# A change to a kernel

A Trainium2 kernel in raw Bass. Each change is traced through the code before it is run; then its result is given, and at the end why.

## The kernel

This version passes the check below. Parts that the changes do not touch are left out, as marked.

~~~python
from contextlib import ExitStack
import concourse.bass as bass
from concourse import mybir
F32 = mybir.dt.float32
F32R = mybir.dt.float32r
BF16 = mybir.dt.bfloat16
I32 = mybir.dt.int32
ALU = mybir.AluOpType
ACT = mybir.ActivationFunctionType
AX_X = mybir.AxisListType.X
EPS = 1e-5
SLOPE = 0.2
MASKED = -(2.0 ** 100)
def graph_network(nc, x, adj, w_proj, w_att, b_att, attn_w, attn_b, W1, b1, W2, b2,
                  g1, beta1, g2, beta2, out):
    B, N, D = x.shape
    H, K2 = w_att.shape
    KH = K2 // 2
    L = attn_w.shape[0]
    F = W1.shape[2]
    P = N
    G = 4
    S = 2
    TURNS = B // (G * S)
    KD = D // P
    FT = F // P
    NG = G * N
    HW = KH + 2
    XW = D + 2
    assert P == 128 and NG == 512 and H * KH == D and KD == 2
    SLOTS = S * L
    Q = S * H + SLOTS
    def slot(l, s):
        return S * l + s
    with ExitStack() as ctx:
        def sb(name, shape, dt=F32):
            return ctx.enter_context(nc.sbuf_tensor(name, shape, dt))
        def sem(name):
            return ctx.enter_context(nc.semaphore(name))
        w1_hi, w1_lo = (sb(f"w1_{p}", [P, L, KD, F], F32R) for p in ("hi", "lo"))
        w2_hi, w2_lo = (sb(f"w2_{p}", [P, L, FT, D], F32R) for p in ("hi", "lo"))
        PW = D + 2 * H
        wp_hi, wp_lo = (sb(f"wp_{p}", [P, KD, PW], F32R) for p in ("hi", "lo"))
        attw = sb("attw", [P, L, 2 * D])
        gamma1 = sb("gamma1", [P, L, D])
        shift1 = sb("shift1", [P, L, D])
        gamma2 = sb("gamma2", [P, L, D])
        shift2 = sb("shift2", [P, L, D])
# ... lines 49 to 53 left out
        attb = sb("attb", [P, L])
# ... lines 55 to 60 left out
        dve_marks, pool_marks = (iter([slice(i, i + 1) for i in range(MARKS)]) for _ in range(2))
        x0 = sb("x0", [P, S, G, D])
        xs = sb("xs", [P, S, G, D])
        adj_in = sb("adj_in", [P, G, N], I32)
        edge0 = sb("edge0", [P, S, G, N], BF16)
        edge1 = sb("edge1", [P, S, G, N], BF16)
        xa_hi, xa_lo = (sb(f"xa_{p}", [P, G, XW], F32R) for p in ("hi", "lo"))
        nT_hi, nT_lo = (sb(f"nT_{p}", [P, KD, NG], F32R) for p in ("hi", "lo"))
        G_hi, G_lo = (sb(f"G_{p}", [P, FT * NG], F32R) for p in ("hi", "lo"))
        g_full = sb("g_full", [P, 2, NG])
        u = sb("u", [P, 2, NG])
        w = sb("w", [P, 2, NG])
        row_max = sb("row_max", [P, G])
        neg_z = sb("neg_z", [P, G])
        neg_top = sb("neg_top", [P, 2, G])
        src0 = sb("src0", [P, G, H])
        src1 = sb("src1", [P, G])
        dst1 = sb("dst1", [P, G])
        dst_row = sb("dst_row", [32 + H, P], F32R)
        recip0 = sb("recip0", [P, G, H])
        recip1 = sb("recip1", [P, G])
        NORMS = ("l0", "n1", "n2", "end")
# ... lines 83 to 86 left out
        Gh = G_hi[:, :].rearrange("p (f n) -> p f n", f=FT)
        Gl = G_lo[:, :].rearrange("p (f n) -> p f n", f=FT)
        pT0_hi = [Gh[:, i, :] for i in range(2)]
        pT0_lo = [Gl[:, i, :] for i in range(2)]
        xh_hi = G_hi[:, 2 * NG:2 * NG + G * H * HW].rearrange("p (g h c) -> p g h c", g=G, h=H)
        xh_lo = G_lo[:, 2 * NG:2 * NG + G * H * HW].rearrange("p (g h c) -> p g h c", g=G, h=H)
        dst_rows = G_hi[0:32 + H, 5 * NG:6 * NG]
        stage = [u, w]
        watt_b = xs[:, 0, 0:2, :].rearrange("p a b -> p (a b)")[:, 0:H * K2].rearrange("p (h k) -> p h k", h=H)
        prod = xs[:, 1, 0, :]
        wp_in = x0[:, 0, 0:KD, :]
        wsum = x0[:, 1, 0:KD, 0:2 * H]
        rows_in = xs[0:NB + 2 * NK, 1, 1, 0:P]
        b2_b = xs[:, 0, 0:L, :]
        bank = [ctx.enter_context(nc.psum_tensor(f"bank{i}", [P, 512], F32)) for i in range(8)]
        U0, U1, V0, V1, Z, T, R0, R1 = bank
        up_bank = [U0, U1]
        down_bank = [V0, V1]
        agg_bank = [R0, R1]
# ... lines 106 to 111 stand in the diff
        s_stage = [sem(f"stage_loaded{i}") for i in range(2)]
        s_made = sem("pool_consts_made")
        s_prep = sem("prep_step")
        s_cols_ps = sem("columns_turned")
# ... lines 116 to 135 left out
        s_u = sem("masked_ready")
        s_neg_z = sem("neg_z_ready")
        s_src = sem("source_added")
        s_leaky = sem("leaky_done")
# ... lines 140 to 142 left out
        s_pT_lo = sem("probsT_lo")
        s_head = sem("head_summed")
        s_agg = sem("agg_ready")
        s_recip = sem("recip_ready")
        s_scaled = sem("heads_scaled")
        s_sd = sem("src_dst_ready")
        s_dT = sem("dst_turned")
        s_dT_hi = sem("dstT_hi")
        s_dT_lo = sem("dstT_lo")
        s_xa_hi = sem("xa_hi")
        s_xa_lo = sem("xa_lo")
        s_nT = sem("nT_turned")
        s_nT_hi = sem("nT_hi")
        s_nT_lo = sem("nT_lo")
        s_up = sem("up_ready")
        s_g = sem("gelu_full")
        s_g_hi = sem("gelu_hi")
        s_g_lo = sem("gelu_lo")
        s_down = sem("down_ready")
        s_hb_step = sem("residual_scaled")
        s_hb = sem("residual_ready")
        s_aff_step = sem("x_scaled")
        s_aff = sem("x_ready")
        s_sum = {k: sem(f"{k}_sum") for k in NORMS}
# ... lines 167 to 170 left out
        s_norm = {k: sem(f"{k}_norm") for k in NORMS}
# ... lines 172 to 191 left out
        HF = FT // 2
# ... lines 193 to 195 left out
        def weight_dst(b, t1, t2):
            up, l, part = blocks[b]
# ... lines 198 to 201 left out
        def _(sp):
# ... lines 203 to 222 left out
            def store(it, s):
                g0 = it * (S * G) + s * G
                sp.wait_ge(s_norm["end"], it * (S * G) + (s + 1) * G)
# ... lines 226 to 232 left out
            with sp.Fori(0, TURNS - 1) as it:
                for s in range(S):
                    sp.wait_ge(s_sum["end"], it * (S * G) + (s + 1) * G)
# ... lines 236 to 247 left out
        def _(pool):
# ... lines 249 to 260 left out
            pool.memset(f32(xa_hi[:, :, D:D + 1]), 1.0).then_inc(s_made, 1)
            pool.memset(f32(xa_hi[:, :, D + 1:D + 2]), 0.0).then_inc(s_made, 1)
            pool.memset(f32(xa_lo[:, :, D:D + 2]), 0.0).then_inc(s_made, 1)
            pool.wait_ge(s_ready, 1)
            def masks(it, s):
# ... lines 266 to 270 left out
                pool.tensor_tensor(edge1[:, s, :, :], edge1[:, s, :, :],
                                   spread(ident[:, :].rearrange("p (o n) -> p o n", o=1), [P, G, N]),
                                   ALU.add).then_inc(s_self, 1)
# ... lines 274 to 276 left out
            def add_source(it, q, src):
                pool.wait_ge(s_u, it * Q + q + 1)
                if q >= 2:
                    pool.wait_ge(s_pT, it * Q + q - 1)
                b = q % 2
                pool.tensor_tensor(w[:, b, :].rearrange("p (g n) -> p g n", g=G),
                                   u[:, b, :].rearrange("p (g n) -> p g n", g=G),
                                   spread(src.rearrange("p (g o) -> p g o", o=1), [P, G, N]),
                                   ALU.add).then_inc(s_src, 1)
            def inverse_root(it, kind, per, n):
                pool.wait_ge(s_eps[kind], it * per + n + 1)
                pool.tensor_tensor(rstd[kind][:, :], vareps[kind][:, :], half_neg[:, :], ALU.pow)\
                    .then_inc(s_rstd[kind], 1)
            def residual(it, n):
                l, s = n // S, n % S
# ... lines 292 to 307 stand in the diff
                    for h in range(H):
                        add_source(it, s * H + h, src0[:, :, h])
                    inverse_root(it, "l0", S, s)
                add_source(it, S * H, src1[:, :])
                inverse_root(it, "n1", SLOTS, 0)
                for n in range(SLOTS):
                    if n:
                        inverse_root(it, "n2", SLOTS, n - 1)
# ... lines 316 to 324 stand in the diff
                inverse_root(it, "end", S, S - 1)
        @block.scalar
        def _(act):
            act.dma_start(wp_in, w_proj.rearrange("(k p) d -> p k d", p=P)).then_inc(s_wp, 16)
            act.dma_start(watt_b, all_partitions(w_att.rearrange("h k -> (h k)"), H * K2)
                          .rearrange("p (h k) -> p h k", h=H)).then_inc(s_wp, 16)
            for dst, src, n in ((attw, attn_w, L * 2 * D), (gamma1, g1, L * D), (shift1, beta1, L * D),
                                (gamma2, g2, L * D), (shift2, beta2, L * D)):
# ... lines 333 to 335 left out
            act.dma_start(attb[:, :], all_partitions(attn_b, L)).then_inc(s_consts, 16)
            act.wait_ge(s_prep, 4 * KD)
            act.dma_start(b2_b.rearrange("p l d -> p (l d)"), all_partitions(b2.rearrange("l d -> (l d)"), L * D))\
               .then_inc(s_consts, 16)
            for b, (up, l, part) in enumerate(blocks):
                act.wait_ge(s_stage[b % 2], 16 * (b // 2 + 1))
                if up:
                    act.wait_ge(s_cols, 1)
                    c = NB + l * KD + part
                    act.activation(weight_dst(b, w1_hi, w2_hi), stage_flat(b), ACT.Identity,
                                   scale=cols[:, c:c + 1]).then_inc(s_hi_done, 1)
# ... lines 347 to 349 left out
            def xT_hi(it, s):
                for k in range(KD):
                    act.wait_ge(s_xT, it * (S * KD) + s * KD + k + 1)
                    act.activation(nT_hi[:, k, :], [Z, T][k][:, :], ACT.Copy).then_inc(s_xT_hi, 1)
            def xh_parts(it, s):
                act.wait_ge(s_drow, it * S + s + 1)
                act.activation(dst_rows[0:H, :], U0[0:H, :], ACT.Copy).then_inc(s_drow_hi, 1)
                for g in range(G):
                    act.wait_ge(s_proj, it * (S * G) + s * G + g + 1)
                    act.activation(xh_hi[:, g, :, 0:KH],
                                   out0_bank[g][:, 0:D].rearrange("p (h c) -> p h c", h=H), ACT.Copy)\
                       .then_inc(s_xh_hi, 1)
            def exponential(it, q):
                act.wait_ge(s_leaky, it * Q + q + 1)
                b = q % 2
                for g in range(G):
                    c = slice(g * N, (g + 1) * N)
                    ins = act.activation(w[:, b, c], w[:, b, c], ACT.Exp, bias=neg_top[:, b, g:g + 1])
                ins.then_inc(s_p, 1)
            def probsT_hi(it, q):
                act.wait_ge(s_pT, it * Q + q + 1)
                heads = q < S * H
                act.activation(pT0_hi[q % 2] if heads else nT_hi[:, 0, :],
                               pT_bank[q % 2 if heads else 0][:, :], ACT.Copy).then_inc(s_pT_hi, 1)
            def dstT_hi(it, n):
                act.wait_ge(s_dT, it * SLOTS + n + 1)
                act.activation(dst_row[0:G, :], T[0:G, 0:P], ACT.Copy).then_inc(s_dT_hi, 1)
            def nT_hi_parts(it, n):
                for k in range(KD):
                    act.wait_ge(s_nT, it * (SLOTS * KD) + n * KD + k + 1)
                    act.activation(nT_hi[:, k, :], [Z, T][k][:, :], ACT.Copy).then_inc(s_nT_hi, 1)
            def xa_hi_parts(it, n):
                l, s = n // S, n % S
                src = x0 if l == 0 else xs
                if l == 0:
                    act.wait_ge(s_norm["l0"], it * (S * G) + (s + 1) * G)
                else:
                    act.wait_ge(s_aff, it * (SLOTS * G) + (n - S + 1) * G)
                if n:
                    act.wait_ge(s_agg, it * (SLOTS * G) + n * G)
# ... lines 390 to 397 stand in the diff
                for s in range(S):
                    xT_hi(it, s)
                    xh_parts(it, s)
                    for h in range(H + 1):
                        q = s * H + h
                        if h < H:
# ... lines 404 to 410 stand in the diff
                    for f in range(FT):
                        e = n * FT + f
                        act.wait_ge(s_up, it * (SLOTS * FT) + e + 1)
                        if e >= 2:
                            act.wait_ge(s_g_lo, it * (SLOTS * FT) + e - 1)
                        b = bias1[:, l * FT + f:l * FT + f + 1]
# ... lines 417 to 424 stand in the diff
            def split_matmul(dst, a_hi, a_lo, b_hi, b_lo, first, last):
                pe.matmul(dst, a_hi, b_hi, start=first, stop=False)
                pe.matmul(dst, a_hi, b_lo, start=False, stop=False)
                return pe.matmul(dst, a_lo, b_hi, start=False, stop=last)
# ... lines 429 to 431 left out
            pe.transpose(T[:, 0:nr], rows_in, ident[0:nr, 0:nr]).then_inc(s_cols_ps, 1)
            pe.wait_ge(s_cols, 1)
            done = 0
            for b, (up, l, part) in enumerate(blocks):
                if not up:
# ... lines 437 to 439 left out
                for f in range(FT):
                    mm = pe.matmul([Z, U0][part][:, l * FT + f:l * FT + f + 1],
                                   stage_flat(b)[:, f * P:(f + 1) * P], cols[:, c:c + 1], start=True, stop=True)
                mm.then_inc(s_bmm, 1)
# ... lines 444 to 449 left out
            def project(it, s):
                pe.wait_ge(s_x[s], it * 16 + 16)
                transposes_to([Z, T], x0[:, s, :, :], s_xT)
                pe.wait_ge(s_xT_lo, it * (S * KD) + (s + 1) * KD)
                for k in range(KD):
                    mm = split_matmul(U0[0:H, :], wp_hi[:, k, D + H:PW], wp_lo[:, k, D + H:PW],
                                      nT_hi[:, k, :], nT_lo[:, k, :], k == 0, k == KD - 1)
                mm.then_inc(s_drow, 1)
                if s == 0:
                    pe.wait_ge(s_sum["n2"], it * (SLOTS * G) + 1)
                for g in range(G):
                    if s:
                        pe.wait_ge(s_scaled, it * (S * G) + (s - 1) * G + g + 1)
                    c = slice(g * P, (g + 1) * P)
                    for k in range(KD):
                        mm = split_matmul(out0_bank[g][:, 0:D + H], nT_hi[:, k, c], nT_lo[:, k, c],
                                          wp_hi[:, k, 0:D + H], wp_lo[:, k, 0:D + H], k == 0, k == KD - 1)
                    mm.then_inc(s_proj, 1)
# ... lines 468 to 473 stand in the diff
                for g in range(G):
                    t = pe.transpose(dst[:, g * P:(g + 1) * P], w[:, q % 2, g * P:(g + 1) * P], ident[:, :])
                t.then_inc(s_pT, 1)
            def head_sum(it, s, h):
                q = s * H + h
                if h == 0:
                    pe.wait_ge(s_xh_lo, it * (S * G) + (s + 1) * G)
                pe.wait_ge(s_pT_lo, it * Q + q + 1)
                for g in range(G):
                    c = slice(g * P, (g + 1) * P)
# ... lines 484 to 502 stand in the diff
                    split_matmul(agg_bank[g % 2][:, 0:XW], nT_hi[:, 0, c], nT_lo[:, 0, c],
                                 xa_hi[:, g, :], xa_lo[:, g, :], True, True).then_inc(s_agg, 1)
# ... lines 505 to 570 stand in the diff
            def prep(ins):
                steps[0] += 1
                ins.then_inc(s_prep, 1)
                dve.wait_ge(s_prep, steps[0])
            dve.wait_ge(s_wp, 32)
            for k in range(KD):
                for side in range(2):
                    prep(dve.tensor_tensor(prod.rearrange("p (h c) -> p h c", h=H),
                                           wp_in[:, k, :].rearrange("p (h c) -> p h c", h=H),
                                           watt_b[:, :, side * KH:(side + 1) * KH], ALU.mult))
                    prep(dve.tensor_reduce(wsum[:, k, side * H:(side + 1) * H],
                                           prod.rearrange("p (h c) -> p h c", h=H), AX_X, ALU.add))
            for part, src in ((slice(0, D), wp_in), (slice(D, PW), wsum)):
# ... lines 584 to 586 left out
            dve.tensor_copy(cols[:, :], T[:, 0:NB + 2 * NK]).then_inc(s_cols, 1)
# ... lines 588 to 594 left out
            for b, (is_up, l, part) in enumerate(blocks):
                dve.wait_ge(s_hi_done, b + 1)
                hi, lo = weight_dst(b, w1_hi, w2_hi), weight_dst(b, w1_lo, w2_lo)
                if is_up:
                    n_up += 1
                    dve.wait_ge(s_bmm, n_up)
                    c = NB + l * KD + part
                    dve.scalar_tensor_tensor(lo, stage_flat(b), cols[:, c:c + 1], f32(hi),
                                             ALU.mult, ALU.subtract).then_inc(s_lo_done, 1)
                else:
                    dve.tensor_tensor(lo, stage_flat(b), f32(hi), ALU.subtract).then_inc(s_lo_done, 1)
            prep(dve.tensor_tensor(bias1_part[:, :], Z[:, 0:NB], cols[:, 0:NB], ALU.add))
# ... lines 607 to 612 stand in the diff
            dve.tensor_copy(recip1[:, 3:4], attb[:, 0:1]).then_inc(s_ready, 1)
            def low_part(dst, src, hi):
                return dve.tensor_tensor(dst, src, f32(hi), ALU.subtract)
            def xT_lo(it, s):
                for k in range(KD):
                    dve.wait_ge(s_xT_hi, it * (S * KD) + s * KD + k + 1)
                    low_part(nT_lo[:, k, :], [Z, T][k][:, :], nT_hi[:, k, :]).then_inc(s_xT_lo, 1)
            def xh_parts(it, s):
                dve.wait_ge(s_drow_hi, it * S + s + 1)
                if s == 0:
                    dve.memset(f32(xh_hi[:, :, :, KH:KH + 1]), 1.0)
                    dve.memset(f32(xh_hi[:, :, :, KH + 1:HW]), 0.0)
                    dve.memset(f32(xh_lo[:, :, :, KH:HW]), 0.0)
                low_part(dst_rows[32:32 + H, :], U0[0:H, :], dst_rows[0:H, :]).then_inc(s_drow_lo, 1)
                for g in range(G):
# ... lines 628 to 630 left out
                    dve.tensor_tensor(src0[:, g, :], out0_bank[g][:, D:D + H], batt[:, :], ALU.add)\
                       .then_inc(s_xh_lo, 1)
            def masked_scores(it, q, bank_, edge, src):
                b = q % 2
                if q >= 2:
                    dve.wait_ge(s_src, it * Q + q - 1)
                vector_waits(dve, s_z, it * Q + q + 1)
                for g in range(G):
                    ins = dve.tensor_tensor_reduce(
                        out=u[:, b, g * N:(g + 1) * N], in0=bank_[:, g * N:(g + 1) * N], in1=edge[:, g, :],
                        scale=1.0, scalar=-3.0e38, op0=ALU.add, op1=ALU.max, accum_out=row_max[:, g:g + 1])
                ins.then_inc(s_u, 1)
                dve.wait_ge(s_u, it * Q + q + 1)
                dve.scalar_tensor_tensor(neg_z[:, :], row_max[:, :], -1.0, src, ALU.mult, ALU.subtract)\
                   .then_inc(s_neg_z, 1)
                dve.wait_ge(s_neg_z, it * Q + q + 1)
                dve.scalar_tensor_tensor(neg_top[:, b, :], neg_z[:, :], SLOPE, neg_z[:, :], ALU.mult, ALU.min)
            def leaky(it, q):
                dve.wait_ge(s_src, it * Q + q + 1)
                dve.scalar_tensor_tensor(w[:, q % 2, :], w[:, q % 2, :], SLOPE, w[:, q % 2, :],
                                         ALU.mult, ALU.max).then_inc(s_leaky, 1)
            def probsT_lo(it, q):
                heads = q < S * H
                dve.wait_ge(s_pT_hi, it * Q + q + 1)
                low_part(pT0_lo[q % 2] if heads else nT_lo[:, 0, :], pT_bank[q % 2 if heads else 0][:, :],
                         pT0_hi[q % 2] if heads else nT_hi[:, 0, :]).then_inc(s_pT_lo, 1)
            def row_stats(it, kind, per, n, g, rows):
                e = it * (per * G) + n * G + g + (1 if kind == "n2" else 0)
                dve.wait_ge(s_sum[kind], e + 1)
                dve.bn_stats(stats[kind][:, g, :], rows).then_inc(s_stat[kind], 1)
            def mean_var(it, kind, per, n):
                for g in range(G):
                    if g == 0:
                        vector_waits(dve, s_stat[kind], it * (per * G) + (n + 1) * G)
                    ins = dve.bn_aggr(meanvar[kind][:, g, :], stats[kind][:, g, :])
                ins.then_inc(s_var[kind], 1)
                dve.wait_ge(s_var[kind], it * per + n + 1)
                dve.tensor_scalar(vareps[kind][:, :], meanvar[kind][:, :, 1], EPS, None, ALU.add)\
                   .then_inc(s_eps[kind], 1)
            def normalize(it, kind, per, n, g, dst, rows):
                if g == 0:
                    dve.wait_ge(s_rstd[kind], it * per + n + 1)
# ... lines 673 to 695 stand in the diff
                l, s = n // S, n % S
                rows = (x0 if l == 0 else xs)[:, s, g, :]
# ... lines 698 to 704 stand in the diff
                dve.tensor_tensor_reduce(out=junk, in0=rows, in1=attw[:, l, 0:D], scale=1.0,
                                         scalar=attb[:, l:l + 1], op0=ALU.mult, op1=ALU.add,
                                         accum_out=src1[:, g:g + 1])
                dve.tensor_tensor_reduce(out=junk2, in0=rows, in1=attw[:, l, D:2 * D], scale=1.0,
                                         scalar=0.0, op0=ALU.mult, op1=ALU.add,
                                         accum_out=dst1[:, g:g + 1]).then_inc(s_sd, 1)
            def xa_lo_parts(it, n):
                l, s = n // S, n % S
                dve.wait_ge(s_xa_hi, it * SLOTS + n + 1)
                low_part(xa_lo[:, :, 0:D], (x0 if l == 0 else xs)[:, s, :, :], xa_hi[:, :, 0:D]).then_inc(s_xa_lo, 1)
# ... lines 715 to 733 stand in the diff
                    low_part(nT_lo[:, k, :], [Z, T][k][:, :], nT_hi[:, k, :]).then_inc(s_nT_lo, 1)
            def feed_forward_sum(it, n, g):
                s = n % S
                dve.wait_ge(s_down, it * (SLOTS * G) + n * G + g + 1)
# ... lines 738 to 744 stand in the diff
            def end_sum(it, s, g):
                dve.wait_ge(s_aff, it * (SLOTS * G) + (SLOTS - S + s) * G + g + 1)
                dve.tensor_tensor(xs[:, s, g, :], xs[:, s, g, :], x0[:, s, g, :], ALU.add)\
                   .then_inc(s_sum["end"], 1)
                row_stats(it, "end", S, s, g, xs[:, s, g, :])
# ... lines 750 to 808 stand in the diff
                mean_var(it, "end", S, S - 1)
                end_norm(it, S - 1)
_INS = ['x', 'adj', 'L0_gnn_W_proj', 'L0_gnn_W_att', 'L0_gnn_b_att', 'L1_gnn_attn_w', 'L1_gnn_attn_b',
# ... lines 812 to 832 left out
~~~

## The check

Each version is built for the chip and then run in the instruction-level simulator with its race detector on. The run must end, and the outputs must be finite and agree with the reference within bounds. A version can fail by a data race, a semaphore race, a deadlock, NaN or inf, wrong values, a read of memory that it has not written, or a refusal by the build. The simulator fills memory that was never written with NaN and refuses most reads of bytes that still belong to an earlier tile.

## Change 1, to the kernel above

~~~diff
--- before.py
+++ after.py
@@ -106,6 +106,7 @@
         out0_bank = [R0, R1, V0, V1]
         z_bank = [Z, U0]
         pT_bank = [T, U1]
+        DST_AT, SCORES_AT = 4, 6
         s_rows = sem("rows_loaded")
         s_consts = sem("consts_loaded")
         s_wp = sem("proj_loaded")
@@ -292,16 +293,20 @@
                 pool.wait_ge(s_nT, it * (SLOTS * KD) + (n + 1) * KD)
                 for g in range(G):
                     pool.tensor_tensor(xs[:, s, g, :], xs[:, s, g, :], gamma1[:, l, :], ALU.mult).then_inc(s_hb_step, 1)
-                for g in range(G):
                     pool.wait_ge(s_hb_step, it * (SLOTS * G) + n * G + g + 1)
                     pool.tensor_tensor(xs[:, s, g, :], xs[:, s, g, :], shift1[:, l, :], ALU.add).then_inc(s_hb, 1)
             def affine(it, n):
                 l, s = n // S, n % S
                 for g in range(G):
-                    pool.wait_ge(s_norm["n2"], it * (SLOTS * G) + n * G + g + 1)
-                    pool.tensor_tensor(xs[:, s, g, :], xs[:, s, g, :], gamma2[:, l, :], ALU.mult).then_inc(s_aff_step, 1)
+                    if n + S < SLOTS:
+                        pool.wait_ge(s_sd, it * (SLOTS * G) + (n + S) * G + g + 1)
+                    else:
+                        pool.wait_ge(s_norm["n2"], it * (SLOTS * G) + n * G + g + 1)
+                    pool.tensor_tensor(xs[:, s, g, :], xs[:, s, g, :], gamma2[:, l, :], ALU.mult)\
+                        .then_inc(s_aff_step, 1)
                     pool.wait_ge(s_aff_step, it * (SLOTS * G) + n * G + g + 1)
-                    pool.tensor_tensor(xs[:, s, g, :], xs[:, s, g, :], shift2[:, l, :], ALU.add).then_inc(s_aff, 1)
+                    pool.tensor_tensor(xs[:, s, g, :], xs[:, s, g, :], shift2[:, l, :], ALU.add)\
+                        .then_inc(s_aff, 1)
             with pool.Fori(0, TURNS) as it:
                 for s in range(S):
                     masks(it, s)
@@ -316,9 +321,10 @@
                         affine(it, n - 1)
                         if n - 1 >= SLOTS - S:
                             inverse_root(it, "end", S, n - 1 - (SLOTS - S))
+                    if n + 1 < SLOTS:
+                        add_source(it, S * H + n + 1, src1[:, :])
                     residual(it, n)
                     if n + 1 < SLOTS:
-                        add_source(it, S * H + n + 1, src1[:, :])
                         inverse_root(it, "n1", SLOTS, n + 1)
                 inverse_root(it, "n2", SLOTS, SLOTS - 1)
                 affine(it, SLOTS - 1)
@@ -390,8 +396,8 @@
                 act.activation(xa_hi[:, :, 0:D], src[:, s, :, :], ACT.Copy).then_inc(s_xa_hi, 1)
             def attention(it, n):
                 q = S * H + n
-                dstT_hi(it, n)
                 exponential(it, q)
+                xa_hi_parts(it, n)
                 probsT_hi(it, q)
                 nT_hi_parts(it, n)
             with act.Fori(0, TURNS) as it:
@@ -404,7 +410,7 @@
                             exponential(it, q)
                         if h:
                             probsT_hi(it, q - 1)
-                xa_hi_parts(it, 0)
+                dstT_hi(it, 0)
                 attention(it, 0)
                 for n in range(SLOTS):
                     l = n // S
@@ -417,8 +423,9 @@
                         act.activation(g_full[:, f % 2, :], up_bank[f % 2][:, :], ACT.Gelu, bias=b)\
                            .then_inc(s_g, 1)
                         act.activation(Gh[:, f, :], up_bank[f % 2][:, :], ACT.Gelu, bias=b).then_inc(s_g_hi, 1)
+                        if n + 1 < SLOTS and f == DST_AT:
+                            dstT_hi(it, n + 1)
                     if n + 1 < SLOTS:
-                        xa_hi_parts(it, n + 1)
                         attention(it, n + 1)
         @block.tensor
         def _(pe):
@@ -468,6 +475,8 @@
             def head_scores(it, s, h):
                 if h == 0:
                     pe.wait_ge(s_drow_lo, it * S + s + 1)
+                if h >= 2:
+                    pe.wait_ge(s_u, it * Q + s * H + h - 1)
                 pe.matmul(z_bank[h % 2][:, :], sel[:, h, :], dst_rows, start=True, stop=True).then_inc(s_z, 1)
             def turn_probs(it, q, dst):
                 pe.wait_ge(s_p, it * Q + q + 1)
@@ -484,19 +493,21 @@
                     mm = split_matmul(out0_bank[g][:, h * HW:(h + 1) * HW], pT0_hi[h % 2][:, c], pT0_lo[h % 2][:, c],
                                       xh_hi[:, g, h, :], xh_lo[:, g, h, :], True, True)
                 mm.then_inc(s_head, 1)
-            def dst_scores(it, n):
+            def turn_dst(it, n):
                 pe.wait_ge(s_sd, it * (SLOTS * G) + (n + 1) * G)
                 pe.transpose(T[0:G, 0:P], dst1[:, :], ident[:, :]).then_inc(s_dT, 1)
+            def dst_scores(it, n):
                 pe.wait_ge(s_dT_lo, it * SLOTS + n + 1)
                 for g in range(G):
                     mm = pe.matmul(Z[:, g * P:(g + 1) * P], sel[0:32 + G, g, :], dst_row[0:32 + G, :],
                                    start=True, stop=True)
                 mm.then_inc(s_z, 1)
-            def aggregate(it, n):
+            def aggregate(it, n, graphs):
                 q = S * H + n
-                pe.wait_ge(s_xa_lo, it * SLOTS + n + 1)
-                pe.wait_ge(s_pT_lo, it * Q + q + 1)
-                for g in range(G):
+                for g in graphs:
+                    if g == 0:
+                        pe.wait_ge(s_xa_lo, it * SLOTS + n + 1)
+                        pe.wait_ge(s_pT_lo, it * Q + q + 1)
                     if g >= 2:
                         pe.wait_ge(s_sum["n1"], it * (SLOTS * G) + n * G + g - 1)
                     c = slice(g * P, (g + 1) * P)
@@ -505,66 +516,78 @@
             def turn_norm(it, n):
                 pe.wait_ge(s_norm["n1"], it * (SLOTS * G) + (n + 1) * G)
                 transposes_to([Z, T], xs[:, n % S, :, :], s_nT)
-            def up(it, n):
+            def up(it, n, f):
                 l = n // S
-                for f in range(FT):
-                    e = n * FT + f
-                    c = slice(f * P, (f + 1) * P)
-                    if f == 0:
-                        pe.wait_ge(s_nT_lo, it * (SLOTS * KD) + n * KD + 1)
-                    if e >= 2:
-                        pe.wait_ge(s_g_hi, it * (SLOTS * FT) + e - 1)
-                    for k in range(KD):
-                        if f == 0 and k == KD - 1:
-                            pe.wait_ge(s_nT_lo, it * (SLOTS * KD) + (n + 1) * KD)
-                        mm = split_matmul(up_bank[f % 2][:, :], w1_hi[:, l, k, c], w1_lo[:, l, k, c],
-                                          nT_hi[:, k, :], nT_lo[:, k, :], k == 0, k == KD - 1)
-                    mm.then_inc(s_up, 1)
-            def down(it, n, g):
+                e = n * FT + f
+                c = slice(f * P, (f + 1) * P)
+                if f == 0:
+                    pe.wait_ge(s_nT_lo, it * (SLOTS * KD) + n * KD + 1)
+                if e >= 2:
+                    pe.wait_ge(s_g_hi, it * (SLOTS * FT) + e - 1)
+                for k in range(KD):
+                    if f == 0 and k == KD - 1:
+                        pe.wait_ge(s_nT_lo, it * (SLOTS * KD) + (n + 1) * KD)
+                    mm = split_matmul(up_bank[f % 2][:, :], w1_hi[:, l, k, c], w1_lo[:, l, k, c],
+                                      nT_hi[:, k, :], nT_lo[:, k, :], k == 0, k == KD - 1)
+                mm.then_inc(s_up, 1)
+            def down(it, n, g, part):
                 l = n // S
                 c = slice(g * P, (g + 1) * P)
                 e = n * G + g
-                if n == 0 and g < 2:
-                    pe.wait_ge(s_scaled, it * (S * G) + S * G)
-                else:
-                    pe.wait_ge(s_sum["n2"], it * (SLOTS * G) + 1 + e - 1)
-                for f in range(FT):
+                if part == 0:
+                    if e < 2:
+                        pe.wait_ge(s_scaled, it * (S * G) + S * G)
+                    else:
+                        pe.wait_ge(s_sum["n2"], it * (SLOTS * G) + 1 + e - 1)
+                for f in range(part * HF, (part + 1) * HF):
                     if g == 0:
                         pe.wait_ge(s_g_lo, it * (SLOTS * FT) + n * FT + f + 1)
                     mm = split_matmul(down_bank[g % 2][:, 0:D], Gh[:, f, c], Gl[:, f, c],
                                       w2_hi[:, l, f, :], w2_lo[:, l, f, :], f == 0, f == FT - 1)
-                mm.then_inc(s_down, 1)
+                if part:
+                    mm.then_inc(s_down, 1)
             with pe.Fori(0, TURNS) as it:
                 for s in range(S):
                     project(it, s)
                     head_scores(it, s, 0)
                     head_scores(it, s, 1)
                     for h in range(H + 1):
+                        if h + 2 < H:
+                            head_scores(it, s, h + 2)
                         if h < H:
                             turn_probs(it, s * H + h, pT_bank[h % 2])
-                        if h + 2 < H:
-                            head_scores(it, s, h + 2)
                         if h:
                             head_sum(it, s, h - 1)
+                turn_dst(it, 0)
                 dst_scores(it, 0)
                 turn_probs(it, S * H, T)
-                aggregate(it, 0)
+                aggregate(it, 0, range(G))
                 turn_norm(it, 0)
                 for n in range(SLOTS):
-                    up(it, n)
-                    more = n + 1 < SLOTS
+                    m = n + 1
+                    more = m < SLOTS
+                    for f in range(FT):
+                        up(it, n, f)
+                        if more and f == DST_AT:
+                            turn_dst(it, m)
+                        if more and f == SCORES_AT:
+                            dst_scores(it, m)
+                    down(it, n, 0, 0)
+                    down(it, n, 0, 1)
+                    down(it, n, 1, 0)
                     if more:
-                        dst_scores(it, n + 1)
-                    down(it, n, 0)
-                    down(it, n, 1)
+                        turn_probs(it, S * H + m, T)
+                    down(it, n, 1, 1)
                     if more:
-                        turn_probs(it, S * H + n + 1, T)
-                    down(it, n, 2)
+                        aggregate(it, m, range(0, 2))
+                    down(it, n, 2, 0)
                     if more:
-                        aggregate(it, n + 1)
-                    down(it, n, 3)
+                        aggregate(it, m, range(2, G))
+                    down(it, n, 2, 1)
+                    down(it, n, 3, 0)
+                    down(it, n, 3, 1)
                     if more:
-                        turn_norm(it, n + 1)
+                        turn_norm(it, m)
         @block.vector
         def _(dve):
             steps = [0]
@@ -607,6 +630,14 @@
             prep(dve.tensor_tensor(bias1[:, :], U0[:, 0:NB], bias1_part[:, :], ALU.add))
             dve.wait_ge(s_consts, 16 * 8)
             prep(dve.tensor_tensor(shift1[:, :, :], shift1[:, :, :], b2_b, ALU.add))
+            for l in range(1, L):
+                for side in range(2):
+                    prep(dve.tensor_tensor_reduce(
+                        out=prod, in0=attw[:, l, side * D:(side + 1) * D], in1=shift2[:, l - 1, :], scale=1.0,
+                        scalar=attb[:, l:l + 1], op0=ALU.mult, op1=ALU.add, accum_out=recip1[:, 0:1]))
+                    prep(dve.tensor_copy(attb[:, l:l + 1], recip1[:, 0:1]))
+                    prep(dve.tensor_tensor(attw[:, l, side * D:(side + 1) * D],
+                                           attw[:, l, side * D:(side + 1) * D], gamma2[:, l - 1, :], ALU.mult))
             dve.tensor_copy(recip1[:, 0:1], attb[:, 0:1]).then_inc(s_sum["n2"], 1)
             for s in range(S):
                 dve.tensor_copy(recip1[:, 1 + s:2 + s], attb[:, 0:1]).then_inc(s_out[s], 16)
@@ -673,23 +704,23 @@
                 dve.tensor_scalar(dst, rows, meanvar[kind][:, g, 0:1], rstd[kind][:, g:g + 1],
                                   ALU.subtract, ALU.mult).then_inc(s_norm[kind], 1)
             RN = (S + SLOTS) * G
-            def heads_norm(it, s):
+            def heads_take(it, s):
                 dve.wait_ge(s_head, it * (S * H) + (s + 1) * H)
                 dve.wait_ge(s_out[s], it * 16 + 16)
-                for g in range(G):
-                    heads = out0_bank[g][:, 0:H * HW].rearrange("p (h c) -> p h c", h=H)
-                    e = it * (S * G) + s * G + g + 1
-                    dve.reciprocal(recip0[:, g, :], heads[:, :, KH]).then_inc(s_recip, 1)
+                heads = [b[:, 0:H * HW].rearrange("p (h c) -> p h c", h=H) for b in out0_bank]
+                for g in range(G):
+                    dve.reciprocal(recip0[:, g, :], heads[g][:, :, KH]).then_inc(s_recip, 1)
+                for g in range(G):
                     dve.wait_ge(s_recip, it * RN + s * G + g + 1)
-                    rows = xs[:, s, g, :]
-                    dve.tensor_tensor(rows.rearrange("p (h c) -> p h c", h=H), heads[:, :, 0:KH],
+                    dve.tensor_tensor(xs[:, s, g, :].rearrange("p (h c) -> p h c", h=H), heads[g][:, :, 0:KH],
                                       spread(recip0[:, g, :].rearrange("p (h o) -> p h o", o=1), [P, H, KH]),
                                       ALU.mult).then_inc(s_scaled, 1)
-                    dve.wait_ge(s_scaled, e)
-                    dve.scalar_tensor_tensor(rows, rows, 0.0, x0[:, s, g, :], ALU.max, ALU.add)\
-                       .then_inc(s_sum["l0"], 1)
-                    row_stats(it, "l0", S, s, g, rows)
-                mean_var(it, "l0", S, s)
+            def heads_sum(it, s, g):
+                rows = xs[:, s, g, :]
+                dve.wait_ge(s_scaled, it * (S * G) + s * G + g + 1)
+                dve.scalar_tensor_tensor(rows, rows, 0.0, x0[:, s, g, :], ALU.max, ALU.add)\
+                   .then_inc(s_sum["l0"], 1)
+            def heads_norm(it, s):
                 for g in range(G):
                     normalize(it, "l0", S, s, g, x0[:, s, g, :], xs[:, s, g, :])
             def src_dst(it, n, g):
@@ -698,7 +729,7 @@
                 if l == 0:
                     dve.wait_ge(s_norm["l0"], it * (S * G) + s * G + g + 1)
                 else:
-                    dve.wait_ge(s_aff, it * (SLOTS * G) + (n - S) * G + g + 1)
+                    dve.wait_ge(s_norm["n2"], it * (SLOTS * G) + (n - S) * G + g + 1)
                 if g:
                     dve.wait_ge(s_sd, it * (SLOTS * G) + n * G + g)
                 junk, junk2 = (w[:, (n + 1) % 2, i * D:(i + 1) * D] for i in range(2))
@@ -715,19 +746,17 @@
             def dstT_lo(it, n):
                 dve.wait_ge(s_dT_hi, it * SLOTS + n + 1)
                 low_part(dst_row[32:32 + G, :], T[0:G, 0:P], dst_row[0:G, :]).then_inc(s_dT_lo, 1)
+            def attention_sum(it, n, g):
+                l, s = n // S, n % S
+                dve.wait_ge(s_agg, it * (SLOTS * G) + n * G + g + 1)
+                dve.reciprocal(recip1[:, g:g + 1], agg_bank[g % 2][:, D:D + 1]).then_inc(s_recip, 1)
+                dve.wait_ge(s_recip, it * RN + (S + n) * G + g + 1)
+                dve.scalar_tensor_tensor(xs[:, s, g, :], agg_bank[g % 2][:, 0:D], recip1[:, g:g + 1],
+                                         (x0 if l == 0 else xs)[:, s, g, :], ALU.mult, ALU.add)\
+                   .then_inc(s_sum["n1"], 1)
             def attention_norm(it, n):
-                l, s = n // S, n % S
-                x_in = x0 if l == 0 else xs
-                for g in range(G):
-                    dve.wait_ge(s_agg, it * (SLOTS * G) + n * G + g + 1)
-                    dve.reciprocal(recip1[:, g:g + 1], agg_bank[g % 2][:, D:D + 1]).then_inc(s_recip, 1)
-                    dve.wait_ge(s_recip, it * RN + (S + n) * G + g + 1)
-                    dve.scalar_tensor_tensor(xs[:, s, g, :], agg_bank[g % 2][:, 0:D], recip1[:, g:g + 1],
-                                             x_in[:, s, g, :], ALU.mult, ALU.add).then_inc(s_sum["n1"], 1)
-                    row_stats(it, "n1", SLOTS, n, g, xs[:, s, g, :])
-                mean_var(it, "n1", SLOTS, n)
-                for g in range(G):
-                    normalize(it, "n1", SLOTS, n, g, xs[:, s, g, :], xs[:, s, g, :])
+                for g in range(G):
+                    normalize(it, "n1", SLOTS, n, g, xs[:, n % S, g, :], xs[:, n % S, g, :])
             def nT_lo_parts(it, n):
                 for k in range(KD):
                     dve.wait_ge(s_nT_hi, it * (SLOTS * KD) + n * KD + k + 1)
@@ -738,7 +767,6 @@
                 dve.wait_ge(s_hb, it * (SLOTS * G) + n * G + g + 1)
                 dve.tensor_tensor(xs[:, s, g, :], down_bank[g % 2][:, 0:D], xs[:, s, g, :], ALU.add)\
                    .then_inc(s_sum["n2"], 1)
-                row_stats(it, "n2", SLOTS, n, g, xs[:, s, g, :])
             def feed_forward_norm(it, n):
                 for g in range(G):
                     normalize(it, "n2", SLOTS, n, g, xs[:, n % S, g, :], xs[:, n % S, g, :])
@@ -750,59 +778,92 @@
             def end_norm(it, s):
                 for g in range(G):
                     normalize(it, "end", S, s, g, xs[:, s, g, :], xs[:, s, g, :])
+            def rows_of(s, g):
+                return xs[:, s, g, :]
             with dve.Fori(0, TURNS) as it:
                 for s in range(S):
                     xT_lo(it, s)
                     xh_parts(it, s)
                     vector_waits(dve, s_edges, it * S + s + 1)
-                    for h in range(H + 2):
+                    masked_scores(it, s * H, z_bank[0], edge0[:, s, :, :], src0[:, :, 0])
+                    for h in range(H + 1):
+                        if h + 1 < H:
+                            masked_scores(it, s * H + h + 1, z_bank[(h + 1) % 2], edge0[:, s, :, :],
+                                          src0[:, :, h + 1])
                         if h < H:
-                            masked_scores(it, s * H + h, z_bank[h % 2], edge0[:, s, :, :], src0[:, :, h])
-                        if 1 <= h <= H:
-                            leaky(it, s * H + h - 1)
-                        if h >= 2:
-                            probsT_lo(it, s * H + h - 2)
-                    heads_norm(it, s)
+                            leaky(it, s * H + h)
+                        if h:
+                            probsT_lo(it, s * H + h - 1)
+                        if s and 1 <= h <= G:
+                            heads_sum(it, s - 1, h - 1)
+                            row_stats(it, "l0", S, s - 1, h - 1, rows_of(s - 1, h - 1))
+                        if s and h == G:
+                            mean_var(it, "l0", S, s - 1)
+                        if s and h == G + 2:
+                            heads_norm(it, s - 1)
+                    heads_take(it, s)
                 for g in range(G):
                     src_dst(it, 0, g)
-                xa_lo_parts(it, 0)
+                for g in range(G):
+                    heads_sum(it, S - 1, g)
+                    row_stats(it, "l0", S, S - 1, g, rows_of(S - 1, g))
+                mean_var(it, "l0", S, S - 1)
                 for n in range(-1, SLOTS):
                     m = n + 1
                     if n >= 0:
+                        last = n - 1 >= SLOTS - S
+                        if n:
+                            feed_forward_norm(it, n - 1)
+                        else:
+                            heads_norm(it, S - 1)
                         for f in range(FT):
-                            if f == 0 and n:
-                                feed_forward_norm(it, n - 1)
                             dve.wait_ge(s_g_hi, it * (SLOTS * FT) + n * FT + f + 1)
                             low_part(Gl[:, f, :], g_full[:, f % 2, :], Gh[:, f, :]).then_inc(s_g_lo, 1)
-                            g = f - 2
-                            if 0 <= g < G:
-                                if n - 1 >= SLOTS - S:
-                                    end_sum(it, n - 1 - (SLOTS - S), g)
-                                    if g == G - 1:
-                                        mean_var(it, "end", S, n - 1 - (SLOTS - S))
-                                elif m < SLOTS and m >= 1:
-                                    src_dst(it, m, g)
-                        if n - 1 >= SLOTS - S:
-                            end_norm(it, n - 1 - (SLOTS - S))
-                        if m < SLOTS:
-                            xa_lo_parts(it, m)
-                    if m < SLOTS:
+                            if m < SLOTS and f < G:
+                                src_dst(it, m, f)
+                            if m < SLOTS and f == DST_AT:
+                                dstT_lo(it, m)
+                            if m < SLOTS and f == SCORES_AT:
+                                masked_scores(it, S * H + m, Z, edge1[:, m % S, :, :], src1[:, :])
+                            if last and 2 <= f < 2 + G:
+                                end_sum(it, n - 1 - (SLOTS - S), f - 2)
+                        if last:
+                            mean_var(it, "end", S, n - 1 - (SLOTS - S))
+                    elif m < SLOTS:
                         dstT_lo(it, m)
                         masked_scores(it, S * H + m, Z, edge1[:, m % S, :, :], src1[:, :])
+                    if m < SLOTS:
                         leaky(it, S * H + m)
                     if n >= 0:
                         feed_forward_sum(it, n, 0)
-                        feed_forward_sum(it, n, 1)
+                    if m < SLOTS:
+                        xa_lo_parts(it, m)
+                    if n >= 0:
+                        row_stats(it, "n2", SLOTS, n, 0, rows_of(n % S, 0))
+                        if n - 1 >= SLOTS - S:
+                            end_norm(it, n - 1 - (SLOTS - S))
                     if m < SLOTS:
                         probsT_lo(it, S * H + m)
                     if n >= 0:
-                        feed_forward_sum(it, n, 2)
+                        feed_forward_sum(it, n, 1)
+                    if m < SLOTS:
+                        attention_sum(it, m, 0)
+                        row_stats(it, "n1", SLOTS, m, 0, rows_of(m % S, 0))
+                    if n >= 0:
+                        row_stats(it, "n2", SLOTS, n, 1, rows_of(n % S, 1))
+                    if m < SLOTS:
+                        for g in range(1, G):
+                            attention_sum(it, m, g)
+                            row_stats(it, "n1", SLOTS, m, g, rows_of(m % S, g))
+                        mean_var(it, "n1", SLOTS, m)
+                    if n >= 0:
+                        for g in range(2, G):
+                            feed_forward_sum(it, n, g)
+                            row_stats(it, "n2", SLOTS, n, g, rows_of(n % S, g))
+                        mean_var(it, "n2", SLOTS, n)
                     if m < SLOTS:
                         attention_norm(it, m)
                         nT_lo_parts(it, m)
-                    if n >= 0:
-                        feed_forward_sum(it, n, 3)
-                        mean_var(it, "n2", SLOTS, n)
                 feed_forward_norm(it, SLOTS - 1)
                 for g in range(G):
                     end_sum(it, S - 1, g)
~~~

### Trace

1. Hunks in order.
- Constants `DST_AT, SCORES_AT = 4, 6`.
- Pool: `residual` merges its two g loops (`s_hb_step`, `s_hb`). `affine` waits on `s_sd` when n + S < SLOTS. `add_source` for n+1 moves ahead of `residual`.
- Scalar queue: `xa_hi_parts` moves into `attention` behind `exponential`; `dstT_hi` moves to f == 4.
- Tensor queue: `head_scores` gains a wait on `s_u` for h >= 2 and runs ahead of `turn_probs` (Z, U0). `turn_dst` is split off, `aggregate` takes a list of graphs, and `up` and `down` are cut into parts.
- Vector, preparation: `attw` and `attb` of layers 1 and up absorb `gamma2` and `shift2` (`prod`, `recip1`).
- Vector, heads: `heads_norm` splits into `heads_take`, `heads_sum` and `heads_norm`. `src_dst` waits on `s_norm["n2"]`. `row_stats` calls move out of the sums.
- Vector, main loop: `masked_scores` for h+1 runs ahead of `leaky` for h (`u`, `row_max`, `neg_top`). The layer-0 statistics of s-1 move inside the h loop of s.

2. Merged `residual`. For each g the gamma product increments `s_hb_step`, the Pool waits for n*G+g+1, then adds `shift1`. Counts go 1 to 4 for n = 0 and 13 to 16 for n = 3 if SLOTS is 4. Each g waits for its own product, so this closes.

3. Folding into `attw`. Is `prod` free there? It is `xs[:, 1, 0, :]`; its earlier users are the `prep` steps, each awaited before the next. The row `shift1 + b2_b` reads `xs[:, 0, 0:L, :]`, another s index. Each new instruction passes through `prep`, so `recip1[:, 0:1]` is complete before its copy to `attb`. The operands follow `s_consts` at 128. Algebraically, dot(gamma*y + shift, a) + b equals dot(y, gamma*a) + (b + dot(shift, a)); both sides are accumulated into `attb`, as src and dst are only summed. Closed.

4. New `affine` wait. With n + S < SLOTS, `src_dst(n+S, g)` must read the normalized rows before the Pool rescales them. `s_sd` at (n+S)*G+g+1 follows the second reduction for g, and vector code waits between graphs with `if g: dve.wait_ge(s_sd, ...)`. For n = 0, g = 0 the count is 9 and the first reduction was issued just ahead on the same FIFO queue. No cycle is visible here: `src_dst` itself now waits on `s_norm["n2"]`, which the vector engine increments.

5. `head_scores` against the z banks. For h = 2, s = 0, it = 0 the matmul overwrites Z, read by `masked_scores(0)`. The new wait is `s_u` >= 1, and that increment sits on the last of the four reductions over Z. For h = 3 the wait is `s_u` >= 2, covering U0. For h = 7 it is 6. The banks are protected.

6. What did the old position of `head_scores(h+2)` also provide? It stood behind `turn_probs(h)`, which starts with `pe.wait_ge(s_p, it * Q + q + 1)`. So `s_z` for h+2 implied that `exponential(h)` was over. Now `s_z` for h+2 implies only `s_u`. Which buffer relied on this? `masked_scores(q)` writes `neg_top[:, b, :]` with b = q % 2, and `exponential(q-2)` reads the same half as `bias=neg_top[:, b, g:g + 1]`.

7. First trips, it = 0, s = 0, vector queue:
- before the loop: `masked_scores(0)` writes `neg_top[:, 0, :]`.
- h = 0: `masked_scores(1)` writes half 1; then `leaky(0)` increments `s_leaky` to 1. No `probsT_lo`, since `if h:` is false.
- h = 1: `masked_scores(2)` writes half 0 again.

The waits inside `masked_scores(2)` are `s_src` >= 1, `s_z` >= 3, `s_u` >= 3 and `s_neg_z` >= 3. `s_src` 1 is the Pool's `add_source(0)`, ahead of `leaky(0)`. `s_z` 3 is the matmul of `head_scores(2)`, issued before `turn_probs(0)` and dependent on `s_u` >= 1. `s_u` and `s_neg_z` are the vector engine's own.

`exponential(0)` on the scalar engine starts after `s_leaky` >= 1 and issues four activations that read `neg_top[:, 0, 0:4]`. None of the four waits comes after any of them. The write of `neg_top[:, 0, :]` in `masked_scores(2)` and those reads are unordered.

8. Could timing hide it? Both chains start when `leaky(0)` ends: four scalar activations over 128 columns against four vector reductions and two tiny operations. The Trainium skill describes the engines as separate processors that only semaphores order, and unsynchronised access to the same memory as a real hazard. The race does not depend on an exact overlap, and the two chains are of similar length.

9. Does it persist at a middle trip? At h = 2, `masked_scores(3)` writes half 1, last read by `exponential(1)`. The preceding `probsT_lo(0)` waited for `s_pT_hi` >= 1, and the scalar queue issues `exponential(1)` ahead of `probsT_hi(0)`. The Trainium skill gives the ScalarE queue as strict FIFO, so the later trips are ordered through `probsT_lo`. The gap is only at h = 1 of each s, where that earlier `probsT_lo` does not exist.

10. `w` and `u` at the same place: `add_source(2)` waits on `s_pT` >= 1 before it writes `w[:, 0, :]`, and `masked_scores(2)` waits on `s_src` >= 1 before it writes `u[:, 0, :]`. Both close, which leaves `neg_top` alone unprotected.

11. Moved layer-0 statistics. The Pool's s loop still ends with `inverse_root(it, "l0", S, s)`, which waits `s_eps["l0"]` >= 1 for s = 0. Its increment is in `mean_var(it, "l0", S, 0)`, now called at s = 1, h = 4. On the way there the vector queue meets `leaky(H)` at s = 1, h = 0, which waits `s_src` >= H + 1. That increment is `add_source(H)`, queued on the Pool behind `inverse_root("l0", 0)`. The Pool waits for the vector engine and the vector engine for the Pool: a cycle, certain on every schedule, at the start of s = 1. `heads_take(0)` no longer contains the `mean_var` that used to break it.

12. Remaining places. `s_recip` counts in `heads_take` run from s*G+1 to s*G+4, matching the waits. `heads_norm` at h == G + 2 needs H of at least 6; H is not printed, and the cycle above comes earlier. `aggregate` with range(2, G) keeps its `s_sum["n1"]` wait for g >= 2.

13. Ranking. Two faults stand: the unordered write and reads of `neg_top[:, 0, :]` at s = 0, h = 1, and the Pool–vector cycle at s = 1, h = 0. Both are structural. The first is reached about one whole head loop before the stall, since all of s = 0 runs through before the Pool blocks on `s_eps`. With the race detector on during the run, the data race is the forecast for the first failure; the hang is the alternative if the detector lets the `neg_top` accesses through.

Verdict before the run: it fails with a data race (chance of passing: 2 in 100).

### Result

The version failed with a data race.

~~~text
RaceCondition: Single-core race (core 0)
WRITE(neg_top) without proper synchronization with prior op READ(neg_top) which is Activation instruction #30, but this WRITE is only synchronized with Activation instructions through #29.
Prior Instruction I-693 : ACT Activation wait:S[leaky_done]>=R[Activation_tmp_690] out=[dt.float32@w_set:[[1024, 128], [1, 128]]] in=[dt.float32@w_set:[[1024, 128], [1, 128]], dt.float32@neg_top_set:[[8, 128], [1, 1]], 1, 0] func=ActivationFunctionType.Exp 
Current Instruction I-3450 : DVE TensorScalarPtr wait:S[neg_z_ready]>=R[DVE_tmp_3439] out=[dt.float32@neg_top_set:[[8, 128], [1, 4]]] in=[dt.float32@neg_z_set:[[4, 128], [1, 4]], 0.2, dt.float32@neg_z_set:[[4, 128], [1, 4]]] op0=AluOpType.mult reverse0=False op1=AluOpType.min reverse1=False apply_transpose=False is_tensor_scalar_addr=False is_scalar_tensor_tensor=True is_tensor_tensor_scan=False negate_second_output=False 
~~~

## Trying a fix

Step 7: the message's Activation #30 (I-693), behind `leaky_done`, reads `neg_top`; DVE I-3450 rewrites it behind only `neg_z_ready`. The repair can order each rewrite after `exponential(q-2)`, for which `s_p` counts. Step 11's `s_eps["l0"]` cycle also has to be broken, here by moving `inverse_root` among the next head sources.

~~~diff
--- before.py
+++ after.py
@@ -313,5 +313,7 @@
                     for h in range(H):
                         add_source(it, s * H + h, src0[:, :, h])
-                    inverse_root(it, "l0", S, s)
+                        if s and h == G + 1:
+                            inverse_root(it, "l0", S, s - 1)
+                inverse_root(it, "l0", S, S - 1)
                 add_source(it, S * H, src1[:, :])
                 inverse_root(it, "n1", SLOTS, 0)
@@ -676,4 +678,6 @@
                    .then_inc(s_neg_z, 1)
                 dve.wait_ge(s_neg_z, it * Q + q + 1)
+                if q >= 2:
+                    dve.wait_ge(s_p, it * Q + q - 1)
                 dve.scalar_tensor_tensor(neg_top[:, b, :], neg_z[:, :], SLOPE, neg_z[:, :], ALU.mult, ALU.min)
             def leaky(it, q):
~~~

`s_p` at it * Q + q - 1 counts `exponential(q-2)`, whose `leaky(q-2)` already precedes the wait on the vector queue, so it adds no cycle. On the Pool, source h = 5 needs only scores made before `mean_var` at h = 4, and the root precedes `heads_norm` at h = 6. This rests on H of at least 6, likely from the change's own h == G + 2. The remaining risk is a further fault in the large reordering. Chance of passing: 85 in 100.

The patched version passed the check.

The pass confirms the two edits together; neither ran alone, and nothing ran on a chip. The `s_p` wait cures the race. It gives up the overlap of the `neg_top` write, and what follows it, with `exponential(q-2)` only at the third head of each s, because later heads were already ordered through `probsT_lo`. More `neg_top` slots would be another place. "behind only `neg_z_ready`" is false: `s_src`, `s_z` and `s_u` are awaited too. "needs only scores" omits the source's `s_pT` wait. H was a stated guess; the pass bears out that it is at least 6, since otherwise `heads_norm(it, 0)` would never be called and `src_dst(it, 0, g)` would wait for ever.

## Why change 1 failed

The rule that decides it is in the Trainium skill's architecture overview: engines are ordered by semaphores alone, and it calls such unsynchronised access a real hazard, so a chip is exposed. A wholly replaced bias could cancel in the softmax short of overflow or underflow (not run).

Before the change, `turn_probs` stood ahead of `head_scores(it, s, h + 2)`, and its `s_p` wait protected the bias; the added `s_u` wait protects the z bank alone.

The trace in hindsight. The forecast was right. Steps 6 and 7 decided it: the lost `s_p` order, then the four waits of `masked_scores(2)`.

Step 6 overstates with "Now `s_z` for h+2 implies only `s_u`": for h >= 1 the matmul also follows `turn_probs(h-1)`, so `s_p` has reached that head; at h = 0, the deciding trip, the words hold. Step 1 lists `masked_scores` for h+1 ahead of `leaky` for h among the changes, but the old loop issued `masked_scores`, `leaky` and `probsT_lo` in the same order; what removed the order is the move on the tensor queue. Step 13 is wrong that all of s = 0 runs through before the Pool blocks on `s_eps`: the Pool reaches that wait right after `add_source(H-1)`, before `leaky(H-1)`; it is the vector queue that finishes s = 0 before it stalls.

The result settles the timing doubt of step 8: the detector objected to the pair. It leaves the cycle of step 11 not run; recounted, that cycle holds from the printed lines, and the patched version lacks it, since `inverse_root(it, "l0", S, s - 1)` now follows `add_source` at h == G + 1. In the failing version the vector queue might stall earlier, at `s_edges`, whose increment is left out.

To carry over. When a matmul is moved ahead of an instruction that waits on another engine, list every buffer whose reuse relied on that wait through the matmul's semaphore, down to small per-row operands such as an activation bias, and check the first trips where later waits do not yet exist.
